# A change to a kernel

A Trainium2 kernel in raw Bass. Each change is traced through the code before it is run; then its result is given, and at the end why.

## The inputs

From the reference program:

~~~python
kernel_name = 'mk_recurrent_d1_jaxref_r8_1667d9'
~~~

The reference program's inputs, by name, type and shape:

~~~text
L0_attn_hidden_states: float32 [2, 1024, 256]
L0_attn_in_proj_w: float32 [1344, 256]
L0_attn_conv_w: float32 [768, 4]
L0_attn_conv_b: float32 [768]
L0_attn_dt_bias: float32 [64]
L0_attn_A_log: float32 [64]
L0_attn_D: float32 [64]
L0_attn_norm_w: float32 [512]
L0_attn_out_proj_w: float32 [256, 512]
L0_ffn_router_w: float32 [256, 8]
L0_ffn_gate_w: float32 [8, 256, 512]
L0_ffn_up_w: float32 [8, 256, 512]
L0_ffn_down_w: float32 [8, 512, 256]
~~~

## The kernel

This version passes the check below. Parts that the changes do not touch are left out, as marked.

~~~python
from contextlib import ExitStack
import concourse.bass as bass
import numpy as np
from concourse import mybir
FP32 = mybir.dt.float32
I32 = mybir.dt.int32
U32 = mybir.dt.uint32
ALU = mybir.AluOpType
ACT = mybir.ActivationFunctionType
AX = mybir.AxisListType
P = 128
BATCH, SEQ, DM = 2, 1024, 256
DIN, HEADS, HD, NST, KC = 512, 64, 8, 128, 4
EXPERTS, DFF = 8, 512
EPS = 1e-5
TOK = BATCH * SEQ
TILES = TOK // P
TB = SEQ // P
GT = 4
GROUPS = TILES // GT
GW = GT * P
QB = TB // GT
DK = DM // P
HB = DIN // P
XB = HB + 2
LEVELS = 7
PAIRS = LEVELS // 2
SUF = PAIRS
XSLOTS = SUF + 1
HALF = P // 2
DIAG, NEAR = PAIRS * P, (PAIRS + 1) * P
RW_X = DIN + HEADS
WIDE = 3
KF = DFF // P
NT = TILES + EXPERTS - 1
WE = DK * DFF * 2 + KF * DM
RW = HEADS + EXPERTS
XW = DM + 2
FXN = 4
WSLOTS = 2
FIN = 3
LAST = FIN * GT
RING_A, RING_D = 3, 5
C_ID, C_SUM, C_ONE, C_TRI = 0, 1, XSLOTS + 1, XSLOTS + 2
C_MASK = C_TRI + 1
C_NEAR = C_MASK + PAIRS + 1
C_REACH = C_NEAR + 1
N_CONST = C_REACH + 5
V_BIAS, V_ALOG, V_D = 0, HEADS, 2 * HEADS
LOG1P_DEGREE = 8
FACTORS = LOG1P_DEGREE // 2
def times(lev, bit):
    return [t for t in range(P) if (t >> lev) & 1 == bit]
def sources_of(lev):
    low = times(lev, 0)
    return low if lev < WIDE else sorted(low, key=lambda t: (t % (1 << lev), t))
def levels_of(j):
    return 2 * j + 1, 2 * j + 2
def constant_matrices():
    k, t = np.arange(P)[:, None], np.arange(P)[None, :]
    within, masks, reach = [], [], []
    for j in range(PAIRS):
        low, high = levels_of(j)
        lev = np.repeat([low, high], HALF)
        source = np.array(sources_of(low) + sources_of(high))
        target = np.array(times(low, 1) + times(high, 1))
        within.append((k >> lev == source >> lev) & (k > source))
        masks.append((lev[:, None] == lev) & (source[:, None] >> lev + 1 == target >> lev + 1))
    within.append(k > t)
    masks += [k == t, k + 1 == 2 * (t % HALF) + 1]
    for lev in [*range(1, LEVELS), LEVELS, 0, 0]:
        of = np.arange(P) if lev == LEVELS else np.array(times(lev, 1))
# ... lines 73 to 75 left out
def log1p_factors():
    cheb = np.polynomial.chebyshev.Chebyshev.interpolate(
        lambda u: np.log1p(u) / u, LOG1P_DEGREE, domain=[0, 1])
    lead = cheb.convert(kind=np.polynomial.Polynomial, domain=[0, 1], window=[0, 1]).coef[-1]
    roots = [r for r in cheb.roots() if r.imag > 0]
    assert len(roots) == FACTORS and lead > 0
    return [(s ** 0.5, -s ** 0.5 * r.real, s * r.imag ** 2)
            for r, s in zip(roots, [lead] + [1.0] * (FACTORS - 1))]
BLOCKS = HB + XB
CUT = [0, 2, 5, 8]
CHUNKS = {"rank": (1, 0), "conv": (0, 1), "flush": (0, 0), "pair": (3, 0), "head": (1, 1), "norm": (0, 0),
          "sort": (0, 0), "mid": (0, PAIRS + 2), "turn": (1, 0), "tail": (1, 0),
          "tx": (1, 0), "gu": (0, 2), "dn": (1, 0), "fy": (0, 0),
          "sum": (0, 0), "rn": (0, 0), "bring": (0, 0), "scale": (0, 0), "load": (0, 0), "fin": (0, 0), "last": (0, 0)}
ORDER = [HB + HB, HB + HB + 1, *range(HB, 2 * HB), *range(HB)]
AHEAD = 4
SORT_AT = 2
UNITS = [0, 1, 2, 2, 1, 2, 2, 1, 2, 2, 2, 2, 2, 2, 2]
TAIL_STEPS = {("tail", LAST - 1): [("rn", 0, 0), ("bring", 0, 0), ("bring", 1, 0)],
# ... lines 95 to 102 left out
RN_TILES = [(0, LAST), (LAST, LAST + 2), (LAST + 2, LAST + 3), (LAST + 3, LAST + 4)]
def expert_unit(k):
    steps = [("tx", 0, 0)] * (k == 0)
    if k > 1:
        steps.append(("fy", k - 2, 0))
    if k < NT:
        steps.append(("gu", k, 0))
    if k + 1 < NT:
        steps.append(("tx", k + 1, 0))
    if 0 < k <= NT:
        steps.append(("dn", k - 1, 0))
    return steps
# ... lines 115 to 157 left out
def mixer_moe_kernel(nc, x_in, w_main, w_dr, conv_c, head_v, norm_c, w_out, w_gate, w_up, w_down,
                     consts, out):
    STEPS, AT, A_END, D_END = schedule()
    FIRST = STEPS.index(("pair", 0, 0, *AT["pair", 0, 0]))
    A_P1 = 3 * GROUPS
    FACTOR = [tuple(float(v) for v in f) for f in log1p_factors()]
    x_dram = x_in.rearrange("(t p) d -> p t d", p=P)
    xs_dram = nc.dram_tensor("x_by_expert", [NT * P, XW], FP32).ap()
    xr_dram = nc.dram_tensor("source_rows", [TILES, P, RW_X], FP32).ap()
    g_dram = nc.dram_tensor("gate_rows", [TOK + 2, DM], FP32).ap()
    o_dram = nc.dram_tensor("mixer_rows", [TOK, DM], FP32).ap()
# ... lines 169 to 172 left out
    with ExitStack() as ctx:
        def sb(name, cols, dt=FP32):
            return ctx.enter_context(nc.sbuf_tensor(name, [P, cols], dt))
        def sem(name):
            return ctx.enter_context(nc.semaphore(name))
        CONST = sb("CONST", N_CONST * P)[:, :].rearrange("p (m t) -> p m t", m=N_CONST)
        W_MAIN = sb("W_MAIN", DK * 2 * (DIN + P))[:, :].rearrange("p (k n) -> p k n", k=DK)
        W_DR = sb("W_DR", DK * RW)[:, :].rearrange("p (k n) -> p k n", k=DK)
        CONVC = sb("CONVC", XB * 5)[:, :].rearrange("p (b j) -> p b j", j=5)
        HEADV = sb("HEADV", 3 * HEADS)
        DPART = sb("DPART", 1)
        NORMC = sb("NORMC", HB)
        W_OUT = sb("W_OUT", HB * DM)[:, :].rearrange("p (b n) -> p b n", b=HB)
        DT = sb("DT", TILES * HEADS)
        DA = sb("DA", TILES * HEADS)
        PROB = sb("PROB", TILES)
        POS = sb("POS", TILES, U32)
        EXPERT_OF = sb("EXPERT_OF", NT + 1, I32)
        MHALF = sb("MHALF", TILES)
        VARS = sb("VARS", TILES)
        RNORM = sb("RNORM", TILES)
        EPSB = sb("EPSB", 1)
        EA = sb("EA", HEADS)
        ZERO = sb("ZERO", XW)[:, :]
        ARENA_COLS = 44300
        ARENA = sb("ARENA", ARENA_COLS)
        place = [0]
        def part(cols):
            at = place[0]
            place[0] += cols
            assert place[0] <= ARENA_COLS, place[0]
            return ARENA[:, at:at + cols]
        XNT_FLAT = part(DK * TOK)
        XNT = XNT_FLAT.rearrange("p (k t) -> p k t", k=DK)
        HIST = part(XB * (KC - 1)).rearrange("p (b j) -> p b j", b=XB)
        CARRY = part(XB * (KC - 1)).rearrange("p (b j) -> p b j", b=XB)
        CTERM = part(XB * (KC - 1)).rearrange("p (b j) -> p b j", b=XB)
        XBC, GATE = [], []
# ... lines 211 to 216 left out
        WEXP = part(WSLOTS * WE).rearrange("p (e c) -> p e c", e=WSLOTS)
        FX = [part(XW) for _ in range(FXN)]
        FXT = [part(DM).rearrange("p (k t) -> p k t", k=DK) for _ in range(2)]
        FT = part(DFF)
        FH = [part(DFF) for _ in range(2)]
        TZ, OC = part(DM), part(DM)
        FY = [part(DM) for _ in range(2)]
        TOKENS = part(NT).bitcast(U32)
        PB = part(NT)
        rows_at = place[0]
        XS_FLAT = [part(XSLOTS * RW_X + HEADS) for _ in range(2)]
        XS = [flat[:, 0:XSLOTS * RW_X].rearrange("p (l c) -> p l c", l=XSLOTS) for flat in XS_FLAT]
        DT2 = [flat[:, SUF * RW_X + DIN:] for flat in XS_FLAT]
        E = part(XSLOTS * P).rearrange("p (l c h) -> p l c h", l=XSLOTS, c=2)
        ETOT = [part(P).rearrange("p (c h) -> p c h", c=2) for _ in range(2)]
        E2 = [part(XSLOTS * HEADS).rearrange("p (l h) -> p l h", l=XSLOTS) for _ in range(2)]
        GM = [part((PAIRS + 1) * P + HALF) for _ in range(2)]
        SQS = part(P)
        BC_FLAT = part(2 * PAIRS * GW)
        BC = BC_FLAT.rearrange("p (w j c n) -> p w j c n", w=2, j=PAIRS, c=GT)
        W1 = [part(HALF) for _ in range(2)]
        YN = part(HB * HALF).rearrange("p (b t) -> p b t", b=HB)
        ET = [part((LEVELS + 2) * 64) for _ in range(4)]
        ETS = [part(P) for _ in range(2)]
        DAR = [part(2 * HEADS) for _ in range(2)]
        Y = [part(DIN).rearrange("p (b t) -> p b t", b=HB) for _ in range(2)]
        SQ = part(DIN).rearrange("p (b t) -> p b t", b=HB)
        S = part(DIN)
        S1 = part(DIN)
        BT = [part(P) for _ in range(2)]
        O_FLAT = part(GT * DM)
        O = [O_FLAT[:, i * DM:(i + 1) * DM] for i in range(GT)]
        ZERO1 = O_FLAT[:, 0:XW]
        SPP = part(GT * HEADS)
        SPQ = part(FACTORS * GT * HEADS).rearrange("p (f c) -> p f c", f=FACTORS)
        SPB = part(FACTORS)
        place[0] = conv_end
        X = part(TILES * XW).rearrange("p (t d) -> p t d", d=XW)
        XN = X
        STATS = part(TILES * 6).rearrange("p (t s) -> p t s", t=TILES)
        MV = part(TILES * 2).rearrange("p (t s) -> p t s", t=TILES)
        VE = part(TILES)
        RS = part(TILES)
        DTR = part(TILES * RW)
        TE = TILES * EXPERTS
        SIG, R1, R2 = (part(TE) for _ in range(3))
        HOTX = part(TE + EXPERTS)
        HOT = HOTX[:, 0:TE]
        IOTA, IOTAF = part(EXPERTS), part(EXPERTS)
        IOTAT, IOTATF = part(NT * EXPERTS), part(NT * EXPERTS)
        FIRST_OF = part(TILES)
        CNTI, CNTS = part(EXPERTS).bitcast(I32), part(EXPERTS).bitcast(I32)
        CNTF, BASE128 = part(EXPERTS), part(EXPERTS)
        ENDS = [part(EXPERTS), part(EXPERTS)]
        LE = part(NT * EXPERTS)
        EXF = part(NT)
        POSF = part(TILES)
        IOTAK = part(TILES)
        assert place[0] <= rows_at, place[0]
        def rows4(flat, n):
            return flat[:, n * GT * DM:(n + 1) * GT * DM].rearrange("p (t d) -> p t d", d=DM)
        ZX, ZO = ([rows4(flat, n) for n in range(FIN)] for flat in (XNT_FLAT, CONV0_FLAT))
        LX, LG = (rows4(flat, FIN) for flat in (XNT_FLAT, CONV0_FLAT))
        ZG = [rows4(CONV0_FLAT, FIN + 1), rows4(WEXP[:, 0, :], 0), rows4(WEXP[:, 1, :], 0)]
        BANKS = [ctx.enter_context(nc.psum_tensor(f"BANK{i}", [P, 512], FP32)) for i in range(RING_A + RING_D)]
        BA, BD = BANKS[:RING_A], BANKS[RING_A:]
        def sems(names):
            return [sem(n) for n in names.split()]
        a_written, a_moved, d_written, d_moved = sems("a_written a_moved d_written d_moved")
        dve_chain, sp_chain, spq_made, spb_made = sems("dve_chain sp_chain spq_made spb_made")
        x_loaded = [sem(f"x_loaded{g}") for g in range(GROUPS)]
        ident_in, taps_in, consts_in, w_loaded, iota_made, zero_made, slots_zeroed = sems(
            "ident_in taps_in consts_in w_loaded iota_made zero_made slots_zeroed")
        var_ready, rstd_ready, xn_ready = sems("var_ready rstd_ready xn_ready")
        abs_ready, u_ready, ea_ready, da_ready, sig_ready, hot_ready = sems(
            "abs_ready u_ready ea_ready da_ready sig_ready hot_ready")
        v_ready, routed, scattered, w_out_scaled, taps_halved = sems(
            "v_ready routed scattered w_out_scaled taps_halved")
        acc_made, taps_done, tanh_done, carry_chain, conv_chain = sems(
            "acc_made taps_done tanh_done carry_chain conv_chain")
        e2_ready, x_scaled, s1_ready, y0_ready, bc_sorted, rows_out = sems(
            "e2_ready x_scaled s1_ready y0_ready bc_sorted rows_out")
        w1_ready, yd_made, yn_made = sems("w1_ready yd_made yn_made")
        rows_in = [[sem(f"rows_in{par}_{j}") for j in range(PAIRS)] for par in range(2)]
        hg_ready, sq_made, sq_summed, p_chain, y_chain = sems("hg_ready sq_made sq_summed p_chain y_chain")
        o_stored = sems("o_stored0 o_stored1")
        wgu_in, wdn_in = sems("wgu_in0 wgu_in1"), sems("wdn_in0 wdn_in1")
        fx_loaded = [sem(f"fx_loaded{i}") for i in range(FXN)]
        ft_ready, token_kept, fy_made, rn_ready, z_stored = sems("ft_ready token_kept fy_made rn_ready z_stored")
        g_scattered = sems("g_scattered0 g_scattered1")
        x_back, o_back, g_back = ([sem(f"{n}_back{g}") for g in range(FIN + 1)] for n in "xog")
        o_scaled = sem("o_scaled")
        fin_chain, fin_made, last_chain, last_made = sems("fin_chain fin_made last_chain last_made")
        block = ctx.enter_context(nc.Block())
        SP_OPS = FACTORS + 1
        def ident():
            return CONST[:, C_ID, :]
        def bit(ap, lev, value):
            m = 1 << lev
            return ap.rearrange("p b (q o m) -> p b q o m", o=2, m=m)[:, :, :, value, :]
        OFF, NEW = PAIRS, PAIRS + 1
        def bank_of_a(n):
            return BA[n % RING_A]
        def bank_of_d(n):
            return BD[n % RING_D]
        def a_of(kind, t, j=0):
            return AT[kind, t, 0][0] + j + 1
        def d_of(kind, t, j=0):
            return AT[kind, t, 0][1] + j + 1
        def conv_of(q, i):
            return AT["conv", q, i][1] + 1
        def before(q, i):
            n = ORDER.index(i)
            return None if n == 0 or (q > 0 and n in CUT) else ORDER[n - 1]
        def nth_acc(q, i):
            return q * XB + ORDER.index(i) + 1
        def nth_tanh(q, i):
            return q * BLOCKS + ORDER.index(i) + 1
        def cols_of(t):
            return slice((t % GT) * P, (t % GT + 1) * P)
        def heads_of(ap, t, n=1):
            return ap[:, t * HEADS:(t + n) * HEADS]
        def load_gate_up(k):
            slot = k % WSLOTS
            e = nc.sync.value_load(EXPERT_OF[0:1, k:k + 1], min_val=0, max_val=EXPERTS - 1)
            for at, w in ((0, w_gate), (DK * DFF, w_up)):
                nc.sync.dma_start(WEXP[:, slot, at:at + DK * DFF].rearrange("p (k n) -> p k n", k=DK).unsqueeze(1),
                                  w[bass.ds(e, 1)].rearrange("e (k p) n -> p e k n", p=P)).then_inc(wgu_in[slot], 16)
        def load_down(k):
            slot = k % WSLOTS
            e = nc.sync.value_load(EXPERT_OF[0:1, k:k + 1], min_val=0, max_val=EXPERTS - 1)
            nc.sync.dma_start(WEXP[:, slot, 2 * DK * DFF:].rearrange("p (k n) -> p k n", k=KF).unsqueeze(1),
                              w_down[bass.ds(e, 1)].rearrange("e (k p) n -> p e k n", p=P)).then_inc(wdn_in[slot], 16)
        def load_rows(k):
            nc.sync.dma_start(FX[k % FXN].unsqueeze(1), xs_tiles[:, k:k + 1, :]).then_inc(fx_loaded[k % FXN], 16)
        @block.sync
        def _(sp):
            consts_dram = consts.rearrange("p (m t) -> p m t", m=N_CONST)
            for g in range(GROUPS):
                if g == 1:
                    sp.dma_start(CONST[:, 0:C_SUM, :], consts_dram[:, 0:C_SUM, :]).then_inc(ident_in, 16)
                    sp.dma_start(W_DR, w_dr.rearrange("(k p) n -> p k n", p=P)).then_inc(ident_in, 16)
                sp.dma_start(X[:, g * GT:(g + 1) * GT, 0:DM],
# ... lines 360 to 363 left out
            for r in range(2):
                sp.dma_start(DPART[r * HEADS:(r + 1) * HEADS, :],
                             head_v[:, V_D:V_D + HEADS].rearrange("o h -> h o")).then_inc(consts_in, 16)
            sp.dma_start(CONST[:, C_SUM:, :], consts_dram[:, C_SUM:, :]).then_inc(consts_in, 16)
            sp.dma_start(NORMC[:, :], norm_c).then_inc(consts_in, 16)
            sp.dma_start(W_OUT, w_out.rearrange("(b p) n -> p b n", p=P)).then_inc(consts_in, 16)
# ... lines 370 to 373 left out
            def sort_rows(t):
# ... lines 375 to 378 left out
                for j in range(PAIRS):
                    if t > 1:
                        sp.wait_ge(d_moved, d_of("mid", t - 2, j))
                    for half, lev in enumerate(levels_of(j)):
                        rows = xr_dram[t].rearrange("(q o m) c -> q o m c", o=2, m=1 << lev)[:, 0, :, :]
                        if lev >= WIDE:
                            rows = rows.rearrange("q m c -> m q c")
                        sp.dma_start(XS[par][half * 64:half * 64 + 64, j, :], rows).then_inc(rows_in[par][j], 16)
            def store_fin(g):
                sp.wait_ge(fin_made, g + 1)
                sp.dma_start(out_dram[:, g * GT:(g + 1) * GT, :], ZX[g]).then_inc(z_stored, 16)
            def store_last(t):
                sp.wait_ge(last_made, t - LAST + 1)
                sp.dma_start(out_dram[:, t:t + 1, :], LX[:, t - LAST:t - LAST + 1, :]).then_inc(z_stored, 16)
            def sp_step(kind, t, i, a, d):
# ... lines 394 to 412 left out
                if kind == "dn":
# ... lines 414 to 416 left out
                    if t + FXN < NT:
                        sp.wait_ge(d_moved, d_of("gu", t, 1))
                        load_rows(t + FXN)
                if kind == "bring" and t <= FIN:
# ... lines 421 to 442 left out
                    if t > LAST:
                        store_last(t - 1)
            for s in STEPS[FIRST:]:
                sp_step(*s)
            store_last(TILES - 1)
            sp.wait_ge(z_stored, 16 * (FIN + GT))
        @block.gpsimd
        def _(pool):
            nc.gpsimd.memset(ZERO[:, 0:DM], 0.0)
            nc.gpsimd.memset(ZERO[:, DM:DM + 1], float(TOK))
            nc.gpsimd.memset(ZERO[:, DM + 1:XW], 0.0)
            nc.gpsimd.memset(ZERO1[:, 0:DM], 0.0)
            nc.gpsimd.memset(ZERO1[:, DM:DM + 1], float(TOK + 1))
            nc.gpsimd.memset(ZERO1[:, DM + 1:XW], 0.0).then_inc(zero_made, 1)
            nc.gpsimd.memset(MHALF[:, :], -0.5)
            nc.gpsimd.memset(EPSB[:, :], 4 * EPS)
            for f in range(FACTORS):
                ins = nc.gpsimd.memset(SPB[:, f:f + 1], FACTOR[f][1])
            ins.then_inc(spb_made, 1)
            nc.gpsimd.iota(IOTA.bitcast(I32), pattern=[[1, EXPERTS]], base=-EXPERTS,
                           channel_multiplier=0)
            nc.gpsimd.iota(IOTAK.bitcast(I32), pattern=[[P, TILES]], base=0, channel_multiplier=1)
            nc.gpsimd.iota(IOTAT.bitcast(I32).rearrange("p (t e) -> p t e", e=EXPERTS),
                           pattern=[[1, NT], [0, EXPERTS]], base=0, channel_multiplier=0).then_inc(iota_made, 1)
            pool.wait_ge(iota_made, 1)
            for g in range(GROUPS):
                pool.wait_ge(var_ready, g + 1)
                nc.gpsimd.tensor_tensor(out=RS[:, g * GT:(g + 1) * GT], in0=VE[:, g * GT:(g + 1) * GT],
                                        in1=MHALF[:, 0:GT], op=ALU.pow).then_inc(rstd_ready, 1)
            pool.wait_ge(routed, 1)
            pool.wait_ge(slots_zeroed, 32)
            pool.wait_ge(xn_ready, GROUPS)
            for t in range(TILES):
                pool.indirect_dma_start(
                    out=xs_dram, out_offset=bass.IndirectOffsetOnAxis(ap=POS[:, t:t + 1], axis=0),
                    in_=XN[:, t, :], in_offset=None).then_inc(scattered, 16)
            pool.wait_ge(da_ready, 1)
            def sources(t):
                par, first = t % 2, t - t % 2
                if t > 1:
                    pool.wait_ge(x_scaled, (t - 1) * XSLOTS)
                def scaled(slot):
                    rows = XS[par][:, slot, 0:DIN].rearrange("p (a h) -> p a h", a=HD)
                    nc.gpsimd.tensor_tensor(
                        out=rows, in0=E2[par][:, slot, :].unsqueeze(1).to_broadcast([P, HD, HEADS]), in1=rows,
                        op=ALU.mult).then_inc(x_scaled, 1)
                pool.wait_ge(a_moved, a_of("pair", first, 1))
                nc.gpsimd.tensor_tensor(
                    out=E2[par][:, SUF, :], in0=E[:, SUF, par, :], in1=heads_of(DT, t), op=ALU.mult).then_inc(e2_ready, 1)
                for j in range(PAIRS):
                    pool.wait_ge(rows_in[par][j], 32 * (t // 2 + 1))
                    nc.gpsimd.tensor_tensor(
                        out=E2[par][:, j, :], in0=E[:, j, par, :], in1=XS[par][:, j, DIN:],
                        op=ALU.mult).then_inc(e2_ready, 1)
                    pool.wait_ge(e2_ready, 4 * t + 2 + j)
                    scaled(j)
                pool.wait_ge(e2_ready, 4 * t + 1)
                scaled(SUF)
            def carry(q):
# ... lines 502 to 504 left out
                for j in range(KC - 1):
# ... lines 506 to 508 left out
                    if j > 1:
                        pool.wait_ge(carry_chain, q // QB * 5 + 2 * j - 1)
                    nc.gpsimd.tensor_tensor(out=to, in0=HIST[:, :, j:], in1=w, op=ALU.mult).then_inc(carry_chain, 1)
                    if j > 0:
                        pool.wait_ge(carry_chain, q // QB * 5 + 2 * j)
                        nc.gpsimd.tensor_tensor(out=CARRY[:, :, 0:n], in0=CARRY[:, :, 0:n], in1=to, op=ALU.add).then_inc(carry_chain, 1)
            def pool_step(kind, t, i, a, d):
                par = t % 2
# ... lines 517 to 528 left out
                if kind == "rn":
                    lo, hi = RN_TILES[t]
                    pool.wait_ge(a_moved, a_of("tail", hi - 1))
                    nc.gpsimd.tensor_tensor(out=RNORM[:, lo:hi], in0=VARS[:, lo:hi], in1=MHALF[:, lo:hi],
                                            op=ALU.pow).then_inc(rn_ready, 1)
                if kind == "mid":
# ... lines 535 to 539 left out
                    nc.gpsimd.tensor_tensor(out=W1[par], in0=W1[par], in1=ET[t % 4][:, 0:HALF],
                                            op=ALU.mult).then_inc(w1_ready, 1)
                    nc.gpsimd.tensor_tensor(
                        out=Y[par], in0=x, in1=ETS[par].unsqueeze(1).to_broadcast([P, HB, P]),
                        op=ALU.mult).then_inc(yd_made, 1)
                    pool.wait_ge(w1_ready, t + 1)
                    if t > 0:
                        pool.wait_ge(y0_ready, t)
                    nc.gpsimd.tensor_tensor(
                        out=YN, in0=bit(x, 0, 0)[:, :, :, 0], in1=W1[par].unsqueeze(1).to_broadcast([P, HB, HALF]),
                        op=ALU.mult).then_inc(yn_made, 1)
                    pool.wait_ge(yd_made, t + 1)
                    pool.wait_ge(yn_made, t + 1)
                    y = bit(Y[par], 0, 1)[:, :, :, 0]
                    nc.gpsimd.tensor_tensor(out=y, in0=y, in1=YN, op=ALU.add).then_inc(y0_ready, 1)
                    if t > 0:
                        pool.wait_ge(d_moved, d_of("mid", t - 1, NEW))
                    if u == 0:
                        zero = ZERO[:, 0:DM].unsqueeze(1).to_broadcast([P, DIN // DM, DM])
                        nc.gpsimd.tensor_tensor(out=S1.rearrange("p (r d) -> p r d", d=DM), in0=zero, in1=zero,
                                                op=ALU.add).then_inc(s1_ready, 1)
                    else:
                        nc.gpsimd.tensor_tensor(
                            out=S1.rearrange("p (a h) -> p a h", a=HD), in0=S.rearrange("p (a h) -> p a h", a=HD),
                            in1=ETOT[t // 2 % 2][:, par, :].unsqueeze(1).to_broadcast([P, HD, HEADS]),
                            op=ALU.mult).then_inc(s1_ready, 1)
                    if t + 1 < TILES:
                        sources(t + 1)
# ... lines 568 to 570 left out
        def _(act):
            def conv_copy(q, i):
                blk, bank = i - HB, bank_of_d(AT["conv", q, i][1])
                act.wait_ge(d_written, conv_of(q, i))
                ins = nc.scalar.activation(XBC[q % 2][:, blk, :], bank[:, :], ACT.Identity,
                                           scale=CONVC[:, blk, KC - 1:KC], bias=CONVC[:, blk, KC:KC + 1])
                if q % QB == 0:
                    ins = nc.scalar.activation(HIST[:, blk, :], bank[:, GW - (KC - 1):GW], ACT.Copy)
                ins.then_inc(acc_made, 1)
# ... lines 580 to 600 left out
            def conv_tanh(q, i):
                blk, bank = i - HB, bank_of_d(AT["conv", q, i][1])
                act.wait_ge(taps_done, nth_acc(q, i))
                nc.scalar.activation(bank[:, :], XBC[q % 2][:, blk, :], ACT.Tanh).then_inc(tanh_done, 1)
            def softplus_squares(g):
                if g > 0:
                    act.wait_ge(sp_chain, (g - 1) * SP_OPS + FACTORS)
                for f in range(FACTORS):
                    ins = nc.scalar.activation(SPQ[:, f, :], heads_of(DA, g * GT, GT), ACT.Square,
                                               scale=FACTOR[f][0], bias=SPB[:, f:f + 1])
                ins.then_inc(spq_made, 1)
            def act_step(kind, t, i, a, d):
# ... lines 613 to 642 left out
                    def spread(columns, source):
                        for c in range(2):
                            for r in range(2):
                                ins = nc.scalar.activation(ET[(t + c) % 4][r * HEADS:(r + 1) * HEADS, columns],
                                                           source[c * HEADS:(c + 1) * HEADS, :], ACT.Exp)
                        ins.then_inc(a_moved, 1)
# ... lines 649 to 651 left out
                if kind == "sort":
                    q = t
                    act.wait_ge(d_moved, conv_of(q, ORDER[1]))
                    if q > 0:
                        act.wait_ge(d_written, d_of("head", q * GT - 1))
# ... lines 657 to 668 left out
                if kind == "head":
                    if t > 1:
                        act.wait_ge(d_moved, d_of("mid", t - 2, NEW))
                    nc.scalar.activation(DT2[par].rearrange("p (r h) -> p r h", r=2),
                                         heads_of(DT, t).unsqueeze(1).to_broadcast([P, 2, HEADS]), ACT.Copy)
# ... lines 674 to 711 left out
                if kind == "gu":
                    if t > 0:
                        act.wait_ge(d_moved, d_of("gu", t - 1, 1))
                    act.wait_ge(d_written, d + 1)
                    nc.scalar.activation(FT, bank_of_d(d)[:, :], ACT.Tanh, scale=0.5).then_inc(ft_ready, 1)
# ... lines 717 to 737 left out
            for s in STEPS[AHEAD + 1:]:
                act_step(*s)
        @block.tensor
        def _(pe):
            pe.wait_ge(ident_in, 16 * 2)
            def bank_a(n):
                pe.wait_ge(a_moved, n - RING_A + 1)
                return bank_of_a(n)
            def bank_d(n):
                if n >= RING_D:
                    pe.wait_ge(d_moved, n - RING_D + 1)
                return bank_of_d(n)
            def pe_step(kind, t, i, a, d):
                par, q, u = t % 2, t // GT, t % TB
                if kind == "rank":
                    bank = bank_a(a)
                    pe.wait_ge(hot_ready, 1)
                    nc.tensor.matmul(bank[:, 0:TE + EXPERTS], lhsT=CONST[:, C_TRI, :], rhs=HOTX, start=True, stop=False)
                    for c in range(TILES):
                        one = HOT[:, c * EXPERTS:(c + 1) * EXPERTS]
                        to = bank[:, (c + 1) * EXPERTS:TE + EXPERTS].rearrange("p (t e) -> p t e", e=EXPERTS)
                        ins = nc.tensor.matmul(to, lhsT=CONST[:, C_ONE, :],
                                               rhs=one.unsqueeze(1).to_broadcast([P, TILES - c, EXPERTS]),
                                               start=False, stop=(c == TILES - 1))
                    ins.then_inc(a_written, 1)
                if kind == "conv":
                    bank = bank_d(d)
                    for k in range(DK):
                        ins = nc.tensor.matmul(
                            bank[:, :], lhsT=W_MAIN[:, k, i * P:(i + 1) * P],
                            rhs=XNT[:, k, t * GW:(t + 1) * GW], start=(k == 0), stop=(k == DK - 1))
                    ins.then_inc(d_written, 1)
                if kind == "pair":
                    pe.wait_ge(da_ready, t // 2 + 1)
                    da = DAR[t // 2 % 2]
                    def sums(bank, at, stationary, moving, cols):
                        return nc.tensor.matmul(bank[:, at:at + cols], lhsT=stationary, rhs=moving, start=True, stop=True)
                    bank = bank_a(a)
                    for slot in range(XSLOTS):
                        ins = sums(bank, slot * P, CONST[:, C_SUM + slot, :], da, P)
                    ins.then_inc(a_written, 1)
                    bank = bank_a(a + 1)
                    sums(bank, 0, CONST[:, C_ONE, :], da, P)
                    sums(bank, P, da, CONST[:, C_REACH + 4, 0:64], 64).then_inc(a_written, 1)
                    sums(bank_a(a + 2), 0, da, CONST[:, C_REACH:C_REACH + 4, :].rearrange("p m t -> p (m t)"),
                         4 * P).then_inc(a_written, 1)
                if kind == "head":
                    pe.wait_ge(d_moved, conv_of(q, ORDER[XB - 1]))
                    pe.wait_ge(bc_sorted, q + 1)
                    bank = bank_d(d)
                    for j in range(PAIRS):
                        nc.tensor.matmul(bank[:, j * P:(j + 1) * P], lhsT=BC[:, 0, j, t % GT, :],
                                         rhs=BC[:, 1, j, t % GT, :], start=True, stop=True)
                    nc.tensor.matmul(bank[:, DIAG:], lhsT=XBC[q % 2][:, HB, cols_of(t)],
                                     rhs=XBC[q % 2][:, HB + 1, cols_of(t)], start=True, stop=True).then_inc(d_written, 1)
                    bank = bank_a(a)
                    for blk in range(HB):
                        ins = nc.tensor.transpose(bank[:, blk * P:(blk + 1) * P], XBC[q % 2][:, blk, cols_of(t)], ident())
                    ins.then_inc(a_written, 1)
                if kind == "turn":
                    bank = bank_a(a)
                    nc.tensor.transpose(bank[:, 0:P], XBC[q % 2][:, HB, cols_of(t)], ident())
                    pe.wait_ge(a_moved, a_of("head", t))
                    pe.wait_ge(d_moved, d_of("head", t))
                    nc.tensor.matmul(bank[:, P:2 * P + HALF],
                                     lhsT=DT2[par], rhs=GM[par][:, DIAG:], start=True, stop=True).then_inc(a_written, 1)
                if kind == "mid":
                    pe.wait_ge(d_moved, d_of("head", t))
                    for j in range(PAIRS):
                        bank = bank_d(d + j)
                        pe.wait_ge(x_scaled, t * XSLOTS + 1 + j)
                        for blk in range(HB):
                            ins = nc.tensor.matmul(bank[:, blk * P:(blk + 1) * P],
                                                   lhsT=XS[par][:, j, blk * P:(blk + 1) * P],
                                                   rhs=GM[par][:, j * P:(j + 1) * P], start=True, stop=True)
                        ins.then_inc(d_written, 1)
                    bank = bank_d(d + OFF)
                    state = S1 if u == 0 else S
                    if u == 0:
                        pe.wait_ge(s1_ready, t + 1)
                    else:
                        pe.wait_ge(d_moved, d_of("mid", t - 1, NEW))
                    for blk in range(HB):
                        ins = nc.tensor.matmul(bank[:, blk * P:(blk + 1) * P], lhsT=state[:, blk * P:(blk + 1) * P],
                                               rhs=XBC[q % 2][:, HB + 1, cols_of(t)], start=True, stop=True)
                    ins.then_inc(d_written, 1)
                    bank = bank_d(d + NEW)
                    pe.wait_ge(x_scaled, (t + 1) * XSLOTS)
                    pe.wait_ge(a_moved, a_of("turn", t))
                    nc.tensor.matmul(bank[:, :], lhsT=BT[par], rhs=XS[par][:, SUF, 0:DIN], start=True,
                                     stop=True).then_inc(d_written, 1)
                if kind == "tail":
                    bank = bank_a(a)
                    if t == 0:
                        pe.wait_ge(w_out_scaled, 1)
                    pe.wait_ge(hg_ready, t + 1)
                    for blk in range(HB):
                        nc.tensor.matmul(bank[:, 0:DM], lhsT=Y[par][:, blk, :], rhs=W_OUT[:, blk, :],
                                         start=(blk == 0), stop=(blk == HB - 1))
                    pe.wait_ge(sq_summed, t + 1)
                    nc.tensor.matmul(bank[:, DM:DM + 1], lhsT=SQS, rhs=CONST[:, C_ONE, 0:1], start=True,
                                     stop=True).then_inc(a_written, 1)
                if kind == "tx":
                    bank = bank_a(a)
                    pe.wait_ge(fx_loaded[t % FXN], 16 * (t // FXN + 1))
                    for j in range(DK):
                        ins = nc.tensor.transpose(bank[:, j * P:(j + 1) * P], FX[t % FXN][:, j * P:(j + 1) * P], ident())
                    ins.then_inc(a_written, 1)
                if kind == "gu":
                    slot = t % WSLOTS
                    pe.wait_ge(a_moved, a_of("tx", t))
                    pe.wait_ge(wgu_in[slot], 32 * (t // WSLOTS + 1))
                    for n in range(2):
                        bank = bank_d(d + n)
                        for f in range(KF):
                            for j in range(DK):
                                at = (n * DK + j) * DFF + f * P
                                ins = nc.tensor.matmul(bank[:, f * P:(f + 1) * P], lhsT=WEXP[:, slot, at:at + P],
                                                       rhs=FXT[par][:, j, :], start=(j == 0), stop=(j == DK - 1))
                        ins.then_inc(d_written, 1)
                if kind == "dn":
                    slot = t % WSLOTS
                    bank = bank_a(a)
                    pe.wait_ge(wdn_in[slot], 16 * (t // WSLOTS + 1))
                    pe.wait_ge(d_moved, d_of("gu", t, 1))
                    for j in range(KF):
                        at = 2 * DK * DFF + j * DM
                        ins = nc.tensor.matmul(bank[:, 0:DM], lhsT=FH[par][:, j * P:(j + 1) * P],
                                               rhs=WEXP[:, slot, at:at + DM], start=(j == 0), stop=(j == KF - 1))
                    ins.then_inc(a_written, 1)
            for g in range(GROUPS):
                pe.wait_ge(xn_ready, g + 1)
                for h in range(2):
                    if g > 0:
                        pe.wait_ge(a_moved, g * 3 + h - 2)
                    for c in range(2):
                        for k in range(DK):
                            ins = nc.tensor.transpose(BA[h][:, c * DM + k * P:c * DM + (k + 1) * P],
                                                      XN[:, g * GT + 2 * h + c, k * P:(k + 1) * P], ident())
                    ins.then_inc(a_written, 1)
                pe.wait_ge(a_moved, g * 3 + 2)
                for c in range(GT):
                    for k in range(DK):
# ... lines 881 to 884 left out
                if g == 0:
                    pe.wait_ge(w_loaded, 16)
                pe_step(*STEPS[g])
            for s in STEPS[AHEAD:5]:
                pe_step(*s)
            pe.wait_ge(consts_in, 16 * 6)
            for s in STEPS[5:]:
                pe_step(*s)
        @block.vector
        def _(dve):
            chain = [0]
            def link(ins):
                chain[0] += 1
                ins.then_inc(dve_chain, 1)
                dve.wait_ge(dve_chain, chain[0])
            def tt(out, a, b, op):
                return nc.vector.tensor_tensor(out=out, in0=a, in1=b, op=op)
            def variances(g):
# ... lines 903 to 924 left out
            def by_expert(ap):
                return ap.rearrange("p (t e) -> p t e", e=EXPERTS)
            def over_tiles(ap):
                return ap.unsqueeze(1).to_broadcast([P, TILES, EXPERTS])
            def over_experts(ap):
                return ap.unsqueeze(2).to_broadcast([P, TILES, EXPERTS])
            def softplus(g, k):
                dt, u = heads_of(DT, g * GT, GT), heads_of(DA, g * GT, GT)
                if k == 0:
                    dve.wait_ge(spq_made, g + 1)
                else:
                    dve.wait_ge(sp_chain, g * SP_OPS + k)
                if k < FACTORS:
                    ins = nc.vector.scalar_tensor_tensor(out=SPP, in0=SPQ[:, k, :], scalar=FACTOR[k][2],
                                                         in1=u if k == 0 else SPP, op0=ALU.add, op1=ALU.mult)
                else:
                    ins = nc.vector.scalar_tensor_tensor(out=dt, in0=dt, scalar=0.0, in1=SPP, op0=ALU.max, op1=ALU.add)
                ins.then_inc(sp_chain, 1)
            def rates(n):
                dve.wait_ge(sp_chain, (n // 2 + 1) * SP_OPS)
                tt(DAR[n % 2].rearrange("p (c h) -> p c h", c=2), heads_of(DT, 2 * n, 2).rearrange("p (c h) -> p c h", c=2),
                   EA[:, :].unsqueeze(1).to_broadcast([P, 2, HEADS]), ALU.mult).then_inc(da_ready, 1)
            def first_softplus(n):
                if n == 0:
                    dve.wait_ge(ea_ready, 2)
                if n < SP_OPS:
                    softplus(0, n)
                elif n < SP_OPS + 2:
                    rates(n - SP_OPS)
            def taps(q, i, d):
# ... lines 955 to 959 left out
                for j in range(KC - 2, -1, -1):
                    off = KC - 1 - j
                    ins = nc.vector.scalar_tensor_tensor(out=acc[:, off:], in0=bank[:, 0:GW - off],
                                                         scalar=CONVC[:, blk, j:j + 1], in1=acc[:, off:],
                                                         op0=ALU.mult, op1=ALU.add)
                    if off < n:
                        ins.then_inc(conv_chain, 1)
                        dve.wait_ge(conv_chain, done + off)
                if q % QB:
                    dve.wait_ge(carry_chain, q // QB * 5 + 5)
                    ins = tt(acc[:, 0:KC - 1], acc[:, 0:KC - 1], CARRY[:, blk, :], ALU.add)
                ins.then_inc(taps_done, 1)
            def conv_silu(q, i):
                bank = bank_of_d(AT["conv", q, i][1])
                dve.wait_ge(tanh_done, nth_tanh(q, i))
                if i < HB:
                    half, other, to = GATE[q % 2][:, i, :], bank[:, :], GATE[q % 2][:, i, :]
                else:
                    half, other, to = bank[:, :], XBC[q % 2][:, i - HB, :], XBC[q % 2][:, i - HB, :]
                nc.vector.scalar_tensor_tensor(out=to, in0=half, scalar=1.0, in1=other,
                                               op0=ALU.add, op1=ALU.mult).then_inc(d_moved, 1)
            def dve_step(kind, t, i, a, d):
                par, q = t % 2, t // GT
                if kind == "conv":
                    if i >= HB:
                        taps(t, i, d)
                    prev = before(t, i)
                    if prev is not None:
                        conv_silu(t, prev)
                if kind == "flush":
                    conv_silu(t, i)
                if kind == "head":
                    dve.wait_ge(d_written, d + 1)
                    bank = bank_of_d(d)
                    tt(GM[par][:, NEAR:], bank[:, DIAG:].rearrange("p (q o) -> p q o", o=2)[:, :, 1],
                       CONST[:, C_NEAR, 0:HALF], ALU.mult)
                    tt(GM[par][:, 0:NEAR], bank[:, :], CONST[:, C_MASK:C_MASK + PAIRS + 1, :].rearrange("p m t -> p (m t)"),
                       ALU.mult).then_inc(d_moved, 1)
                if kind == "mid":
                    dve.wait_ge(a_moved, a_of("turn", t))
                    def scale(c):
                        dve.wait_ge(d_written, d + c + 1)
                        z, at = bank_of_d(d + c)[:, :].rearrange("p (b n) -> p b n", b=HB), HALF + c * P
                        tt(z, z, ET[t % 4][:, at:at + P].unsqueeze(1).to_broadcast([P, HB, P]),
                           ALU.mult).then_inc(p_chain, 1)
                    def add(lev):
                        c, second = (lev - 1) // 2, lev % 2 == 0
                        dve.wait_ge(p_chain, t * P_TILE + c + 1)
                        if second:
                            dve.wait_ge(y_chain, t * PAIRS + c + 1)
                        elif c == 0:
                            dve.wait_ge(y0_ready, t + 1)
                        else:
                            dve.wait_ge(d_moved, d + c)
                        at = second * HALF
                        z = bank_of_d(d + c)[:, :].rearrange("p (b n) -> p b n", b=HB)[:, :, at:at + HALF]
                        y = bit(Y[par], lev, 1)
                        ins = tt(y, y, z.rearrange("p b (q m) -> p b q m", m=1 << lev), ALU.add)
                        ins.then_inc(d_moved if second else y_chain, 1)
                    def extra(k):
                        later = t // GT + 1
                        if later < GROUPS:
                            if t % GT == 0:
                                softplus(later, k)
                            if t % 2 == 1 and k == SP_OPS - 1:
                                rates(2 * later + t % GT // 2)
                    P_TILE = PAIRS + 1
# ... lines 1027 to 1041 left out
                    dve.wait_ge(p_chain, (t + 1) * P_TILE)
                    dve.wait_ge(d_moved, d + OFF)
                    z = bank_of_d(d + OFF)[:, :].rearrange("p (b t) -> p b t", b=HB)
                    tt(Y[par], Y[par], z, ALU.add).then_inc(d_moved, 1)
                    dve.wait_ge(d_written, d + NEW + 1)
                    dve.wait_ge(s1_ready, t + 1)
                    tt(S, bank_of_d(d + NEW)[:, :], S1, ALU.add).then_inc(d_moved, 1)
                    dve.wait_ge(d_moved, d + NEW)
                    dve.wait_ge(d_moved, conv_of(q, HB - 1))
                    tt(Y[par], Y[par], GATE[q % 2][:, :, cols_of(t)], ALU.mult).then_inc(hg_ready, 1)
                if kind == "sum":
                    dve.wait_ge(sq_made, t + 1)
                    nc.vector.reduce_sum(SQS, SQ.rearrange("p b t -> p t b"), AX.X).then_inc(sq_summed, 1)
                if kind == "gu":
# ... lines 1056 to 1059 left out
                    nc.vector.scalar_tensor_tensor(out=FT, in0=FT, scalar=1.0, in1=bank_of_d(d)[:, :],
                                                   op0=ALU.add, op1=ALU.mult).then_inc(d_moved, 1)
                    dve.wait_ge(d_written, d + 2)
                    dve.wait_ge(d_moved, d + 1)
                    if t > 1:
                        dve.wait_ge(a_written, a_of("dn", t - 2))
                    tt(FH[par], bank_of_d(d + 1)[:, :], FT, ALU.mult).then_inc(d_moved, 1)
                if kind == "fy":
                    dve.wait_ge(a_moved, a_of("dn", t))
                    if t > 1:
                        dve.wait_ge(g_scattered[par], 16 * (t // 2))
                    nc.vector.scalar_tensor_tensor(out=FY[par], in0=TZ, scalar=1.0, in1=OC,
                                                   op0=ALU.add, op1=ALU.mult).then_inc(fy_made, 1)
                if kind == "fin":
                    dve.wait_ge(o_scaled, t + 1)
                    dve.wait_ge(g_back[t], 16)
                    dve.wait_ge(x_back[t], 16)
                    tt(ZG[t], ZO[t], ZG[t], ALU.mult).then_inc(fin_chain, 1)
                    dve.wait_ge(fin_chain, t + 1)
                    tt(ZX[t], ZX[t], ZG[t], ALU.add).then_inc(fin_made, 1)
                if kind == "last":
                    c = t - LAST
# ... lines 1082 to 1084 left out
                    nc.vector.scalar_tensor_tensor(out=LG[:, c, :], in0=O[c], scalar=RNORM[:, t:t + 1],
                                                   in1=LG[:, c, :], op0=ALU.mult, op1=ALU.mult).then_inc(last_chain, 1)
                    dve.wait_ge(last_chain, c + 1)
                    tt(LX[:, c, :], LX[:, c, :], LG[:, c, :], ALU.add).then_inc(last_made, 1)
            dve.wait_ge(taps_in, 16)
            nc.vector.tensor_scalar(CONVC, CONVC, 0.5, None, ALU.mult).then_inc(taps_halved, 1)
            dve.wait_ge(iota_made, 1)
            nc.vector.memset(HOTX[:, TE:], 0.0)
# ... lines 1093 to 1104 left out
            link(nc.vector.tensor_reduce(FIRST_OF, by_expert(R2), AX.X, ALU.min))
            tt(by_expert(HOT), over_tiles(IOTAF), over_experts(FIRST_OF), ALU.is_equal).then_inc(hot_ready, 1)
            dve.wait_ge(a_moved, A_P1)
            dve.wait_ge(consts_in, 16 * 6)
# ... lines 1109 to 1133 left out
            link(tt(by_expert(R1), by_expert(counted[:, 0:TE]), over_tiles(BASE128), ALU.add))
            tt(R1, R1, HOT, ALU.mult).then_inc(a_moved, 1)
            dve.wait_ge(a_moved, rank + 1)
            link(nc.vector.reduce_sum(POSF, by_expert(R1), AX.X))
# ... lines 1138 to 1143 left out
def kernel(**inputs):
    import concourse.bacc as bacc
    from concourse.bass_utils import run_bass_kernel_spmd
    def get(name):
        return np.ascontiguousarray(inputs[name])
    def by_p(a):
        return a.reshape(HEADS, HD, *a.shape[1:]).swapaxes(0, 1).reshape(a.shape)
# ... lines 1151 to 1169 left out
    args = [nc.dram_tensor(f"in_{n}", a.shape, FP32, kind="ExternalInput").ap() for n, a in arrays.items()]
    out = nc.dram_tensor("out_0_dram", [TOK, DM], FP32, kind="ExternalOutput").ap()
# ... lines 1172 to 1175 left out
~~~

## The check

Each version is built for the chip and then run in the instruction-level simulator with its race detector on. The run must end, and the outputs must be finite and agree with the reference within bounds. A version can fail by a data race, a semaphore race, a deadlock, NaN or inf, wrong values, a read of memory that it has not written, or a refusal by the build. The simulator fills memory that was never written with NaN and refuses most reads of bytes that still belong to an earlier tile.

## Change 1, to the kernel above

~~~diff
--- before.py
+++ after.py
@@ -29,6 +29,7 @@
 XSLOTS = SUF + 1
 HALF = P // 2
 DIAG, NEAR = PAIRS * P, (PAIRS + 1) * P
+HALVES = [slice(0, HALF), slice(HALF, P)]
 RW_X = DIN + HEADS
 WIDE = 3
 KF = DFF // P
@@ -296,6 +297,7 @@
             "acc_made taps_done tanh_done carry_chain conv_chain")
         e2_ready, x_scaled, s1_ready, y0_ready, bc_sorted, rows_out = sems(
             "e2_ready x_scaled s1_ready y0_ready bc_sorted rows_out")
+        gm_zeroed = sem("gm_zeroed")
         w1_ready, yd_made, yn_made = sems("w1_ready yd_made yn_made")
         rows_in = [[sem(f"rows_in{par}_{j}") for j in range(PAIRS)] for par in range(2)]
         hg_ready, sq_made, sq_summed, p_chain, y_chain = sems("hg_ready sq_made sq_summed p_chain y_chain")
@@ -464,6 +466,9 @@
             nc.gpsimd.iota(IOTAK.bitcast(I32), pattern=[[P, TILES]], base=0, channel_multiplier=1)
             nc.gpsimd.iota(IOTAT.bitcast(I32).rearrange("p (t e) -> p t e", e=EXPERTS),
                            pattern=[[1, NT], [0, EXPERTS]], base=0, channel_multiplier=0).then_inc(iota_made, 1)
+            for par in range(2):
+                ins = nc.gpsimd.memset(GM[par][:, 0:DIAG], 0.0)
+            ins.then_inc(gm_zeroed, 1)
             pool.wait_ge(iota_made, 1)
             for g in range(GROUPS):
                 pool.wait_ge(var_ready, g + 1)
@@ -786,8 +791,9 @@
                     pe.wait_ge(bc_sorted, q + 1)
                     bank = bank_d(d)
                     for j in range(PAIRS):
-                        nc.tensor.matmul(bank[:, j * P:(j + 1) * P], lhsT=BC[:, 0, j, t % GT, :],
-                                         rhs=BC[:, 1, j, t % GT, :], start=True, stop=True)
+                        for half in HALVES:
+                            nc.tensor.matmul(bank[half, j * HALF:(j + 1) * HALF], lhsT=BC[:, 0, j, t % GT, half],
+                                             rhs=BC[:, 1, j, t % GT, half], start=True, stop=True)
                     nc.tensor.matmul(bank[:, DIAG:], lhsT=XBC[q % 2][:, HB, cols_of(t)],
                                      rhs=XBC[q % 2][:, HB + 1, cols_of(t)], start=True, stop=True).then_inc(d_written, 1)
                     bank = bank_a(a)
@@ -989,12 +995,17 @@
                 if kind == "flush":
                     conv_silu(t, i)
                 if kind == "head":
+                    if t == 0:
+                        dve.wait_ge(gm_zeroed, 1)
                     dve.wait_ge(d_written, d + 1)
                     bank = bank_of_d(d)
                     tt(GM[par][:, NEAR:], bank[:, DIAG:].rearrange("p (q o) -> p q o", o=2)[:, :, 1],
                        CONST[:, C_NEAR, 0:HALF], ALU.mult)
-                    tt(GM[par][:, 0:NEAR], bank[:, :], CONST[:, C_MASK:C_MASK + PAIRS + 1, :].rearrange("p m t -> p (m t)"),
-                       ALU.mult).then_inc(d_moved, 1)
+                    for half in HALVES:
+                        tt(GM[par][half, 0:DIAG].rearrange("p (j t) -> p j t", j=PAIRS)[:, :, half],
+                           bank[half, 0:PAIRS * HALF].rearrange("p (j t) -> p j t", j=PAIRS),
+                           CONST[half, C_MASK:C_MASK + PAIRS, half], ALU.mult)
+                    tt(GM[par][:, DIAG:NEAR], bank[:, DIAG:], ident(), ALU.mult).then_inc(d_moved, 1)
                 if kind == "mid":
                     dve.wait_ge(a_moved, a_of("turn", t))
                     def scale(c):
~~~

### Trace

1. The hunks, in order.
 - Constants: `HALVES = [slice(0, 64), slice(64, 128)]`, a module name.
 - Semaphores: one new, `gm_zeroed`.
 - Pool queue: two memsets of `GM[par][:, 0:DIAG]`, columns 0 to 384 of both GM buffers. The second increments `gm_zeroed`.
 - `pe_step` "head": three 128x128 products become six 64x64 products into `bank[half, j*64:(j+1)*64]`.
 - `dve_step` "head": a wait on `gm_zeroed` at t == 0. The single multiply over columns 0:512 becomes two half-partition multiplies plus one for `DIAG:NEAR` with `ident()`. The increment of `d_moved` moves to the last.

2. Sizes. P = 128, HALF = 64, PAIRS = 3, so DIAG = 384 and NEAR = 512. GM has (3+1)*128 + 64 = 576 columns. `HALVES` stands after `HALF`, so the name resolves. The printed list of semaphores comes to a little over ninety including the new one, and the Trainium skill's overview gives 256 per core. No SBUF or PSUM allocation grows.

3. Can the early memset hit bytes that another buffer uses? GM is a `part` taken after `rows_at = place[0]`. The early-phase buffers X, STATS, HOTX and the rest restart at `conv_end`, and `assert place[0] <= rows_at` bounds them below XS_FLAT. ZX, ZO, ZG, LX and LG are views of XNT_FLAT, CONV0_FLAT and WEXP, all below `rows_at`. ZERO1 is a view of O_FLAT, which is a different part. No printed view overlaps GM, so the zeros are neither destructive nor overwritten from outside.

4. Who else writes GM columns 0:384? The printed writers are the two half multiplies only. With half 0 the output is partitions 0:64, columns j*128 + 0:64. With half 1 it is partitions 64:128, columns j*128 + 64:128. The other two 64x64 blocks of each j keep the zeros through all 16 tiles, since each tile of parity par rewrites the same blocks.

5. Does dropping the off-diagonal blocks change the values? In `constant_matrices`, `lev = np.repeat([low, high], HALF)` and each mask has the factor `(lev[:, None] == lev)`. Rows 0:64 carry the low level and rows 64:128 the high one, so both mixed blocks of each mask were zero. The product there used to be finite times zero; now it is the memset zero. The kept blocks use `CONST[half, C_MASK:C_MASK + PAIRS, half]`, the same mask entries as before. Values agree.

6. The diagonal mask. The fourth mask, `k == t`, stood at C_MASK + PAIRS. Its replacement is `ident()` = `CONST[:, C_ID, :]`. The line that fills matrix 0 is partly left out, but `nc.tensor.transpose(..., ident())` gives that matrix the role of a 128x128 identity. `C_NEAR` is still C_MASK + PAIRS + 1, so no index shifts.

7. Is `C_ID` loaded before VectorE reads it? It arrives with `ident_in`, and the printed VectorE lines wait on `consts_in`, which covers `CONST[:, C_SUM:, :]` only. This is a newly read range. The block opens on TensorE with `pe.wait_ge(ident_in, 16 * 2)`, which is the full count of both DMAs. The head's diag matmul increments `d_written` after that wait, and VectorE does `dve.wait_ge(d_written, d + 1)` before all four multiplies. The chain DMA, `ident_in`, PE, `d_written`, DVE orders the read.

8. TensorE shapes. For j = 0, half 0: lhsT `BC[:, 0, 0, c, 0:64]` is [128, 64], rhs [128, 64], output `bank[0:64, 0:64]`. For j = 0, half 1: output `bank[64:128, 0:64]`. For j = 2, half 1: `bank[64:128, 128:192]`. K stays 128 and M is 64. The tensor-engine page places the column tile by the output's start partition at 0/32/64/96, so 64 is legal with 64 columns. Row of output = source index from w = 0 and column = target index from w = 1, as before.

9. Can a `start=True` hurt a neighbour? The PSUM page says it clears the written-bits of the bank over the quadrants written, not data. Every product here is a single matmul with start and stop, so no open partial sum loses bits, and the diag matmul to columns 384:512 overwrites as well. All six use the same full row extent, so the row-tile collision on that page does not arise.

10. Are the columns that VectorE reads all written? It reads `bank[half, 0:192]` for both halves and `bank[:, 384:512]`. Six products fill 0:192 on all 128 partitions; the diag product fills 384:512. Columns 192:384 hold old contents and nothing in the head step reads them. The following user of the bank is gated by `d_moved`, whose count stays one per head.

11. Shapes on VectorE. Output: [64, 384] viewed [64, 3, 128] then `[:, :, half]` = [64, 3, 64]. in0: [64, 192] viewed [64, 3, 64]. in1: [64, 3, 64]. All start at partition 0 or at partition 64 together, in PSUM and SBUF. Only one tensor input is PSUM and only one is SBUF, so neither the double-PSUM rule nor the different-quadrant hang applies. The last multiply: [128, 128] three times.

12. `gm_zeroed`. The increment sits on the second memset only; does it cover GM[0]? Each Q7 core works its own partitions in order, and the instruction completes when all eight cores have drained, so the first memset is finished for every core by then. The memsets write the same engine's own partition split and nothing on Pool reads them. At t = 0 VectorE waits for 1; head 1, which touches GM[1], is later on the same queue. The semaphore gets one increment and has one wait, so it can be met one way only.

13. TensorE reads Pool's zeros in "mid": `rhs=GM[par][:, j * P:(j + 1) * P]`. It waits `d_moved` at head t, and VectorE raised that after its `gm_zeroed` wait. For t = 1 and t = 15 the same earlier wait in VectorE's stream stands behind the increment.

14. Could the three multiplies without an increment be outstanding when `d_moved` rises? NEAR, half 0, half 1, DIAG are consecutive on VectorE, whose queue is strict FIFO with a pipeline flush after each op; they write disjoint bytes and none reads another's output. The last one carries the completion. Here the question narrows to reuse of GM[par] at t + 2. In tile t's mid step VectorE waits `d_written` through `d + NEW + 1`, which follows all of that tile's GM products on TensorE, and the turn's read precedes them. Those waits are untouched.

15. Deadlock. Pool's memsets follow the iotas and precede `pool.wait_ge(iota_made, 1)`; they wait for nothing. Hence `gm_zeroed` reaches 1 unconditionally. No count of `d_written`, `a_written` or `d_moved` changes: one increment each, at the end of the same step.

16. Weighing. No fault follows from the printed lines. The riskiest new access is the cross-engine reliance on Pool's zeros in mid, closed by `dve.wait_ge(gm_zeroed, 1)` before head 0's `d_moved`. After it comes the VectorE read of `C_ID`, closed by `dve.wait_ge(d_written, d + 1)` behind `pe.wait_ge(ident_in, 16 * 2)`. The forecast is that the version passes.

Verdict before the run: it passes the check (chance of passing: 90 in 100).

### Result

The version passed the check. It also gave the right result on a Trainium2 chip.

## Why change 1 passed

A near version failed with a data race:

~~~text
RaceCondition: Serialization hazard (Pool instruction with Q7 core 4 writing SBUF partitions 64-79 then Pool instruction with Q7 core 0 writing SBUF partitions 64-79): the earlier instruction is Pool instruction #20 and engine Pool is only synchronized with Pool instructions through #4 when the current instruction issues; two Q7 cores both reading, or both writing, the same 16 SBUF partitions at the same time can corrupt data and hang the Pool engine (seen on trn2 hardware). Make the Pool engine wait for the earlier instruction's completion before it issues the current one.
Earlier instruction:
[cut]
~~~

From that version to this one:

~~~diff
--- before.py
+++ after.py
@@ -468,6 +468,5 @@
                            pattern=[[1, NT], [0, EXPERTS]], base=0, channel_multiplier=0).then_inc(iota_made, 1)
             for par in range(2):
-                for n, half in enumerate(HALVES):
-                    ins = nc.gpsimd.memset(GM[par][half, 0:DIAG].rearrange("p (j t) -> p j t", j=PAIRS)[:, :, HALVES[1 - n]], 0.0)
+                ins = nc.gpsimd.memset(GM[par][:, 0:DIAG], 0.0)
             ins.then_inc(gm_zeroed, 1)
             pool.wait_ge(iota_made, 1)
@@ -810,6 +809,4 @@
                                      lhsT=DT2[par], rhs=GM[par][:, DIAG:], start=True, stop=True).then_inc(a_written, 1)
                 if kind == "mid":
-                    if t == 0:
-                        pe.wait_ge(gm_zeroed, 1)
                     pe.wait_ge(d_moved, d_of("head", t))
                     for j in range(PAIRS):
@@ -999,4 +996,6 @@
                     conv_silu(t, i)
                 if kind == "head":
+                    if t == 0:
+                        dve.wait_ge(gm_zeroed, 1)
                     dve.wait_ge(d_written, d + 1)
                     bank = bank_of_d(d)
~~~

The weak place is how the zeros reach the blocks of `GM` that VectorE no longer writes. `nc.gpsimd.memset(GM[par][:, 0:DIAG], 0.0)` covers all 128 partitions from partition 0, so Q7 core k writes 16k to 16k+15, the same split as the printed full-height Pool memsets and iotas before it. Successive instructions then never put two cores on one group of 16 partitions, and no wait between them is needed.

The near version used `GM[par][half, 0:DIAG]`. Its second half starts at partition 64, and cores count from the operand's start, so core 0 takes partitions 64-79. A preceding full-height instruction has core 4 there. The message names exactly that: core 4, then core 0, on 64-79, with Pool synchronized only through #4 and the earlier instruction being #20. The pair is likely one of the full-height memsets or iotas and the first memset starting at 64; the message as printed does not say which. The rule comes from the message.

The zeros then reach TensorE through `dve.wait_ge(gm_zeroed, 1)`, before head 0's `d_moved`, on which mid waits. They are the right values because `(lev[:, None] == lev)` makes the dropped mask blocks zero.

The trace in hindsight. The forecast was right. Step 12 decided it on Pool: "Each Q7 core works its own partitions in order" holds here because both memsets start at partition 0. The step did not check that start, nor name what a start at 64 would do, and step 16 ranked the zeros' ordering first instead. Steps 4, 5, 7 and 13 close the values and the cross-engine order with printed lines. Step 6 rested partly on the left-out filling of matrix 0, and step 14 on the unseen `schedule` for mid t standing before head t + 2; the pass settles both for the simulator, and the chip's result was right too.

To carry over. When a change adds a Pool memset, check the operand's start partition against its unsynchronized Pool neighbours: a start at 64 puts core 0 on partitions that core 4 serves in a full-height instruction, while a full-height memset from 0 keeps the split.
